# A change to a kernel

A Trainium2 kernel in raw Bass. Each change is traced through the code before it is run; then its result is given, and at the end why.

## The inputs

From the reference program:

~~~python
kernel_name = 'mk_xattn_ffn_d1_seqx_r2_228e2e'
~~~

The reference program's inputs, by name, type and shape:

~~~text
x: float32 [8, 1024, 1024]
ctx_2048: float32 [8, 64, 1024]
mask_BxS2_bk0: bool [8, 64]
L0_ffn_weight: float32 [1024, 1024]
L0_ffn_lora_A: float32 [8, 16, 1024]
L0_ffn_lora_B: float32 [8, 1024, 16]
L0_ffn_router_w: float32 [8, 1024]
~~~

## The kernel

This version passes the check below. Parts that the changes do not touch are left out, as marked.

~~~python
import concourse.bass as bass
from concourse import mybir
from contextlib import ExitStack
def xattn_lora_moe_kernel(
    nc: bass.Bass,
    x_in: bass.AP,
    xT_in: bass.AP,
    ctx_in: bass.AP,
    ctxT_in: bass.AP,
    mask_in: bass.AP,
    wT_in: bass.AP,
    bT_in: bass.AP,
    out: bass.AP,
):
    f32 = mybir.dt.float32
    f32r = mybir.dt.float32r
    u8 = mybir.dt.uint8
    u32 = mybir.dt.uint32
    ALU = mybir.AluOpType
    ACT = mybir.ActivationFunctionType
    AX = mybir.AxisListType
    P = 128
    NT, _, D = x_in.shape
    NB, M, _ = ctx_in.shape
    ER, O = bT_in.shape
    WC = wT_in.shape[2]
    LR = WC - O
    E = LR - ER
    R = ER // E
    C = D // P
    HC = C // 2
    H = 512
    TPB = NT // NB
    T2 = 2 * P
    XS = 4
    Q = 4
    QP = P // Q
    DQ = D // Q
    TS = 2
    QS = Q // TS
    EPS = 1e-5
    SCALING = 2.0
    SCALE = float(D) ** -0.5
    MASKED = 1e30
    assert D == 2 * H and O == 2 * H and M * 2 == P and ER == P and TPB % XS == 0
    SIDE = WC // 6 * 2
    W0 = O - 2 * SIDE
    GROUPS = [(0, W0 + LR), (W0 + LR, SIDE), (W0 + LR + SIDE, SIDE)]
    OUTS = [(0, W0), (W0, SIDE), (W0 + SIDE, SIDE)]
    G = len(GROUPS)
    WPARTS = 4
    CP = C // WPARTS
    LAST = (NB - 1, TPB - 1)
    def count(tile, per, more=0):
        b, j = tile
        return b * (TPB * per) + (j * per + more)
    def after(tile, n):
        return (tile[0], tile[1] + n)
    def exists(tile):
        return not isinstance(tile[0], int) or tile[0] * TPB + tile[1] < NT
    def slot(tile):
        return tile[1] % XS
    def pairs(tile, per, more=0):
# ... lines 64 to 66 left out
    with stack:
        def sb(name, shape, dt=f32):
            return stack.enter_context(nc.sbuf_tensor(name, shape, dt))
        def ps(name, shape):
            return stack.enter_context(nc.psum_tensor(name, shape, f32))
        def sem(name):
            return stack.enter_context(nc.semaphore(name))
# ... lines 74 to 81 left out
        ctx_raw = sb("ctx_raw", [P, D])
# ... lines 83 to 85 left out
        mask_raw = sb("mask_raw", [P, M], u8)
# ... lines 87 to 91 left out
        xn = sb("xn", [P, D])
# ... lines 93 to 98 left out
        xT2_hi = sb("xT2_hi", [P, 2, C, P], f32r)
        xT2_lo = sb("xT2_lo", [P, 2, C, P], f32r)
        ident = sb("ident", [P, P])
        one_dth = sb("one_dth", [P, P])
        iota8 = sb("iota8", [P, E])
        neg_half = sb("neg_half", [P, 1])
# ... lines 105 to 129 left out
        gate_num = sb("gate_num", [P, 1])
# ... lines 131 to 139 left out
        h_ps = ps("h_ps", [P, H])
        ro_ps = ps("ro_ps", [P, D])
        st_ps = ro_ps[:, 0:2 * M]
        et_ps = ro_ps[:, H:H + P]
        def base_bank(tile, g):
            return base_ps[g][tile[1] % len(base_ps[g])]
        def lr_ps(tile):
            return base_bank(tile, 0)[:, W0:W0 + LR]
        def half(t, i):
            return t[:, i * H:(i + 1) * H]
        def chunks(t, i):
            return t[:, i * HC:(i + 1) * HC, :].rearrange("p c n -> p (c n)")
        def w_columns(t, g):
            c0, n = GROUPS[g]
            return t[:, :, c0:c0 + n]
# ... lines 155 to 160 left out
        xT_loaded = [[sem(f"xT_loaded{k}_{i}") for i in range(2)] for k in range(2)]
        ctxT_loaded = sem("ctxT_loaded")
        ctxT_rest_loaded = sem("ctxT_rest_loaded")
        xT_rest_loaded = [sem(f"xT_rest_loaded{i}") for i in range(2)]
        x_rest_loaded = sem("x_rest_loaded")
        ctx_loaded = [sem(f"ctx_loaded{i}") for i in range(3)]
        w_loaded = [[sem(f"w_loaded{g}_{r}") for r in range(WPARTS)] for g in range(G)]
        b_loaded = sem("b_loaded")
        CONSTANTS = E + 4
        constants_ready = sem("constants_ready")
        ident_zeroed = sem("ident_zeroed")
        waits_alone = sem("waits_alone")
        w_hi_done = [sem(f"w_hi_done{g}") for g in range(G)]
        w_split = [[sem(f"w_split{g}_{r}") for r in range(WPARTS)] for g in range(G)]
        b_hi_done = sem("b_hi_done")
        b_split = sem("b_split")
        ctx_sum_done = sem("ctx_sum_done")
        ctx_mean_done = sem("ctx_mean_done")
        ctx_centred = sem("ctx_centred")
# ... lines 180 to 184 left out
        ln1_step = sem("ln1_step")
# ... lines 186 to 206 left out
        shift2_done = sem("shift2_done")
        xn_done = sem("xn_done")
        xq_loaded = sem("xq_loaded")
        x2T_done = sem("x2T_done")
        x2T_hi_done = sem("x2T_hi_done")
        x2T_split = sem("x2T_split")
# ... lines 213 to 220 left out
        FREE = 2 * G
        out_done = sem("out_done")
        block = stack.enter_context(nc.Block())
        def w_low(engine, g, r):
            engine.wait_ge(w_hi_done[g], r + 1)
            engine.tensor_tensor(w_part(w_lo, g, r), raw_part(g, r), w_part(w_hi, g, r).bitcast(f32),
                                 ALU.subtract).then_inc(w_split[g][r], 1)
# ... lines 228 to 232 left out
        def _(sp):
            def load_x(tile):
                b, j = tile
                sp.dma_start(x[:, slot(tile), :], x_in[b * TPB + j]).then_inc(x_loaded[slot(tile)], 16)
            def load_xT(tile):
                b, j = tile
                k = j // 2 % 2
                for i in range(2):
                    sp.dma_start(xT_raw[:, k, i], xT_in[b * TPB + (j + i)]).then_inc(xT_loaded[k][i], 16)
            def load_mask(b):
                sp.dma_start(mask_raw[:, :], mask_in[b].partition_broadcast(P)).then_inc(ctx_loaded[2], 16)
            def load_ctx(b):
                sp.dma_start(ctx_raw[0:M, :], ctx_in[b]).then_inc(ctx_loaded[0], 16)
                sp.dma_start(ctx_raw[M:P, :], ctx_in[b]).then_inc(ctx_loaded[1], 16)
            def load_w(g, r):
                sp.dma_start(raw_part(g, r), w_part(wT_in, g, r)).then_inc(w_loaded[g][r], 16)
            def load_ctxT(b):
                sp.dma_start(ctxT_raw[:, :, :], ctxT_in[b]).then_inc(ctxT_loaded, 16)
            def exchange(tile):
                sp.wait_ge(xn_done, count(tile, 1, 1))
                for a in range(Q):
                    sp.dma_start(xq[a * QP:(a + 1) * QP, :, :],
                                 xn[:, a * DQ:(a + 1) * DQ]).then_inc(xq_loaded, 16)
            sp.dma_start(ctxT_raw[:, 0:HC, :], ctxT_in[0][:, 0:HC, :]).then_inc(ctxT_loaded, 16)
            sp.dma_start(xT_raw[:, 0, 0, 0:HC, :], xT_in[0][:, 0:HC, :]).then_inc(xT_loaded[0][0], 16)
            sp.dma_start(x[:, 0, 0:H], x_in[0][:, 0:H]).then_inc(x_loaded[0], 16)
            load_mask(0)
            sp.dma_start(ctx_raw[0:M, :], ctx_in[0]).then_inc(ctx_loaded[0], 16)
            sp.dma_start(xT_raw[:, 0, 1, 0:HC, :], xT_in[1][:, 0:HC, :]).then_inc(xT_loaded[0][1], 16)
            for r in range(WPARTS):
                load_w(0, r)
            load_x((0, 1))
            for r in range(WPARTS):
                load_w(1, r)
            load_xT((0, 2))
            for r in range(WPARTS):
                sp.wait_ge(w_split[0][r], 1)
                load_w(2, r)
            load_x((0, 2))
            sp.dma_start(b_raw, bT_in).then_inc(b_loaded, 16)
            load_xT((0, 4))
            exchange((0, 1))
            sp.wait_ge(b_split, 1)
            load_x((0, 3))
            def step(tile):
                b, j = tile
                if exists(after(tile, 2)):
                    exchange(after(tile, 2))
                sp.wait_ge(out_done, count(tile, G, FREE + G))
                sp.dma_start(out[b * TPB + j], x[:, slot(tile), :]).then_inc(stored[slot(tile)], 16)
                if j % 2 == 0 and exists(after(tile, 6)):
                    sp.wait_ge(xT_split, pairs(after(tile, 2), 2, 2))
                    load_xT(after(tile, 6))
                if exists(after(tile, XS)):
                    sp.wait_ge(stored[slot(tile)], b * (16 * TPB // XS) + 16 * (j // XS + 1))
                    load_x(after(tile, XS))
                if j == 0 and exists((b, TPB)):
                    sp.wait_ge(ctx_split, b + 1)
                    sp.wait_ge(mask_step, b * 3 + 3)
                    load_ctx(b + 1)
                    load_mask(b + 1)
                    sp.wait_ge(ctx_centred, b + 1)
                    load_ctxT(b + 1)
            for j in range(TPB):
# ... lines 297 to 309 left out
        def _(pool):
            pool.memset(ident[:, :], 0.0).then_inc(ident_zeroed, 1)
            pool.wait_ge(ident_zeroed, 1)
            pool.affine_select(out=ident[:, :], in_=ident[:, :], compare_op=ALU.not_equal, fill=1.0,
                               base=0, pattern=[[-1, P]], channel_multiplier=1).then_inc(constants_ready, 1)
            for e in range(E):
                pool.memset(iota8[:, e:e + 1], float(e)).then_inc(constants_ready, 1)
            pool.memset(one_dth[:, :], 1.0 / D).then_inc(constants_ready, 1)
            pool.memset(neg_half[:, :], -0.5).then_inc(constants_ready, 1)
            pool.memset(eps_sum[:, :], EPS * D).then_inc(constants_ready, 1)
            pool.wait_ge(constants_ready, CONSTANTS)
            def norm1(tile):
                pool.wait_ge(ln1_step, count(tile, 2, 2))
                pool.tensor_tensor(var_eps1[:, :], sum_sq1[:, :], eps_sum[:, :], ALU.add).then_inc(var_eps1_done, 1)
                pool.wait_ge(var_eps1_done, count(tile, 1, 1))
                pool.tensor_tensor(rstd1[:, :], var_eps1[:, :], neg_half[:, :], ALU.pow).then_inc(rstd1_done, 1)
            def norm2(tile):
                pool.wait_ge(ln2_step, count(tile, 4, 4))
                pool.tensor_tensor(rstd2[:, :], var_eps2[:, :], neg_half[:, :], ALU.pow).then_inc(rstd2_done, 1)
                pool.wait_ge(neg_mean2_done, count(tile, 1, 1))
                pool.wait_ge(rstd2_done, count(tile, 1, 1))
                pool.tensor_tensor(shift2[:, :], neg_mean2[:, :], rstd2[:, :], ALU.mult).then_inc(shift2_done, 1)
            def step(tile):
                if exists(after(tile, 2)):
                    norm1(after(tile, 2))
                    norm2(after(tile, 2))
            norm1((0, 0))
            ctx_low(pool, 0)
            w_low(pool, 0, 0)
            norm2((0, 0))
            norm1((0, 1))
            w_low(pool, 0, 2)
            w_low(pool, 0, 3)
            pool.wait_ge(w_split[1][0], 1)
            w_low(pool, 1, 1)
            norm2((0, 1))
            pool.wait_ge(w_split[2][1], 1)
            w_low(pool, 2, 2)
            for j in range(TPB):
                step((0, j))
            with pool.Fori(1, NB - 1) as b:
                for j in range(TPB):
                    step((b, j))
            for j in range(TPB):
                step((NB - 1, j))
        @block.scalar
        def _(act):
            def ctxT_high(b):
                act.wait_ge(ctx_centred, b + 1)
                act.copy(ctxT[:, :, 0:M], ctxT_centred[:, :, :]).then_inc(ctxT_hi_done, 1)
            def ctx_high(b):
                act.wait_ge(ctx_loaded[0], b * 16 + 16)
                act.wait_ge(ctx_loaded[1], b * 16 + 16)
                act.wait_ge(readout_done, count((b, 0), 2))
                act.copy(ctx_hi[:, :], ctx_raw[:, :]).then_inc(ctx_hi_done, 1)
            def norm1_mean(tile):
                b, j = tile
                xs = x[:, slot(tile), :]
                junk = x2T[:, :, :].rearrange("p c n -> p (c n)")
                act.wait_ge(x_loaded[slot(tile)], b * (16 * TPB // XS) + 16 * (j // XS + 1))
                if isinstance(b, int) and tile == (0, 0):
                    act.wait_ge(x_rest_loaded, 16)
                act.wait_ge(rstd1_done, count(tile, 1))
                if not isinstance(b, int) or b > 0 or j > 1:
                    act.wait_ge(x2T_split, count(tile, 2, -2))
                act.activation(junk, xs, ACT.Identity, scale=-1.0 / D, accum_out=neg_mean1[:, :]).then_inc(ln1_step, 1)
            def norm1_squares(tile):
                xs = x[:, slot(tile), :]
                junk = x2T[:, :, :].rearrange("p c n -> p (c n)")
                act.wait_ge(ln1_step, count(tile, 2, 1))
                act.activation(junk, xs, ACT.Square, bias=neg_mean1[:, :], accum_out=sum_sq1[:, :]).then_inc(ln1_step, 1)
            def xT_high(tile, i):
                b, j = tile
                k = j // 2 % 2
                act.wait_ge(xT_loaded[k][i], b * (16 * TPB // 4) + 16 * (j // 4 + 1))
                if isinstance(b, int) and tile == (0, 0):
                    act.wait_ge(xT_rest_loaded[i], 16)
                act.wait_ge(sT_done, pairs(tile, 1))
                act.copy(xT_hi[:, i], xT_raw[:, k, i]).then_inc(xT_hi_done, 1)
            def sT_copy(tile):
                act.wait_ge(sT_done, pairs(tile, 1, 1))
                act.wait_ge(scores_done, count(tile, 1))
                act.copy(sT[:, :], s_ps[:, 0:T2]).then_inc(sT_copied, 1)
            def softmax_exp(tile):
                act.wait_ge(softmax_step, count(tile, 5, 3))
                act.wait_ge(e_split_done, count(tile, 1))
                act.wait_ge(x1_done, count(tile, 2))
                act.wait_ge(eT_done, count(tile, 1))
                act.activation(e_all[:, :], s_all[:, :], ACT.Exp, bias=neg_max[:, :],
                               accum_out=e_sum[:, :]).then_inc(exp_done, 1)
                act.activation(e_split[:, 0:M], s_all[:, :], ACT.Exp, bias=neg_max[:, :]).then_inc(exp_done, 1)
            def eT_copy(tile):
                act.wait_ge(eT_done, count(tile, 1, 1))
                act.wait_ge(readout_done, count(tile, 2))
                act.copy(eT[:, :], et_ps).then_inc(eT_copied, 1)
            def norm2(tile):
                act.wait_ge(shift2_done, count(tile, 1, 1))
                act.wait_ge(x2T_done, count(tile, TS))
                act.activation(xn[:, :], x[:, slot(tile), :], ACT.Identity, bias=shift2[:, :],
                               scale=rstd2[:, :]).then_inc(xn_done, 1)
            def x2T_high(tile):
                act.wait_ge(x2T_done, count(tile, TS, TS))
                for i in range(2):
                    act.copy(chunks(xT2_hi[:, tile[1] % 2], i), chunks(x2T, i)).then_inc(x2T_hi_done, 1)
            def gate_exp(tile):
                act.wait_ge(router_step, count(tile, 7, 1))
                act.activation(gate_num[:, :], top8[:, 0:1], ACT.Exp, bias=top8[:, 1:2],
                               scale=-1.0).then_inc(gate_exp_done, 1)
            def hT_high(tile):
                act.wait_ge(hT_done, count(tile, 1, 1))
                act.copy(hT_hi[:, :], h_ps[:, 0:P]).then_inc(hT_hi_done, 1)
            def first_sT_copy():
                act.wait_ge(first_sT_done, 1)
                act.copy(sT[:, 0:P], s_ps[:, 0:P]).then_inc(first_sT_copied, 1)
            def second_sT_copy():
                act.wait_ge(sT_done, 1)
                act.copy(sT[:, P:T2], s_ps[:, P:T2]).then_inc(sT_copied, 1)
            def first_norm2():
                act.wait_ge(shift2_done, 1)
                for i, done in enumerate([first_xn_half, xn_done]):
                    act.activation(half(xn, i).rearrange("p (c a n) -> p a c n", a=Q, n=QP),
                                   x[:, 0, :].rearrange("p (a c n) -> p a c n", a=Q, n=QP)[:, :, i * HC:(i + 1) * HC],
                                   ACT.Identity, bias=shift2[:, :], scale=rstd2[:, :]).then_inc(done, 1)
            def first_x2T_high():
                for i in range(2):
                    act.wait_ge(x2T_done, i + 1)
                    act.copy(chunks(xT2_hi[:, 0], i), base_bank((0, 0), 1 + i)[:, :]).then_inc(x2T_hi_done, 1)
            def b_high():
                act.wait_ge(b_loaded, 16)
                act.copy(b_hi[:, :], b_raw).then_inc(b_hi_done, 1)
            def w_high(g, r):
                act.wait_ge(w_loaded[g][r], 16)
                act.copy(w_part(w_hi, g, r), raw_part(g, r)).then_inc(w_hi_done[g], 1)
            def step(tile):
                b, j = tile
# ... lines 445 to 465 left out
                    eT_copy(nxt2)
                if exists(nxt):
                    x2T_high(nxt)
            act.dma_start(ctxT_raw[:, HC:C, :], ctxT_in[0][:, HC:C, :]).then_inc(ctxT_rest_loaded, 16)
            act.dma_start(xT_raw[:, 0, 0, HC:C, :], xT_in[0][:, HC:C, :]).then_inc(xT_rest_loaded[0], 16)
            act.dma_start(x[:, 0, H:D], x_in[0][:, H:D]).then_inc(x_rest_loaded, 16)
            act.dma_start(ctx_raw[M:P, :], ctx_in[0]).then_inc(ctx_loaded[1], 16)
            act.dma_start(xT_raw[:, 0, 1, HC:C, :], xT_in[1][:, HC:C, :]).then_inc(xT_rest_loaded[1], 16)
            xT_high((0, 0), 0)
            ctxT_high(0)
            norm1_mean((0, 0))
            norm1_squares((0, 0))
            ctx_high(0)
            first_sT_copy()
            xT_high((0, 0), 1)
            softmax_exp((0, 0))
            eT_copy((0, 0))
            for r in range(WPARTS):
                w_high(0, r)
            second_sT_copy()
            first_norm2()
            first_x2T_high()
            for r in range(2):
                w_high(1, r)
            softmax_exp((0, 1))
            for r in range(2, WPARTS):
                w_high(1, r)
            eT_copy((0, 1))
            for i in range(2):
                xT_high((0, 2), i)
            for r in range(3):
                w_high(2, r)
            norm2((0, 1))
            gate_exp((0, 0))
            w_high(2, 3)
            norm1_mean((0, 2))
            norm1_squares((0, 2))
            b_high()
            hT_high((0, 0))
            sT_copy((0, 2))
            x2T_high((0, 1))
            softmax_exp((0, 2))
            eT_copy((0, 2))
            gate_exp((0, 1))
            for i in range(2):
                xT_high((0, 4), i)
            norm2((0, 2))
            norm1_mean((0, 3))
            norm1_squares((0, 3))
            softmax_exp((0, 3))
            hT_high((0, 1))
            eT_copy((0, 3))
            x2T_high((0, 2))
            for j in range(2, TPB):
                step((0, j))
            with act.Fori(1, NB - 1) as b:
                for j in range(TPB):
                    step((b, j))
            for j in range(TPB):
                step((NB - 1, j))
        @block.vector
        def _(dve):
            def mask(b):
                dve.wait_ge(ctx_loaded[2], b * 16 + 16)
                dve.tensor_copy(mask_f[:, :], mask_raw[:, :]).then_inc(mask_step, 1)
                dve.wait_ge(mask_step, b * 3 + 1)
                dve.tensor_scalar(mask_bias[:, :], mask_f[:, :], -1.0, MASKED, ALU.add, ALU.mult)\
                   .then_inc(mask_step, 1)
                dve.reduce_max(any_valid[:, :], mask_f[:, :], AX.X).then_inc(mask_step, 1)
            def ctx_sum_chunks(b):
# ... lines 536 to 540 left out
            def ctx_centre(b):
                dve.wait_ge(ctx_mean_done, b + 1)
                dve.tensor_tensor(ctxT_centred[:, :, :], ctxT_raw[:, :, :],
                                  h_ps[:, P:P + M].unsqueeze(1).to_broadcast([P, C, M]),
                                  ALU.subtract).then_inc(ctx_centred, 1)
            def ctxT_low(b):
                dve.wait_ge(ctxT_hi_done, b + 1)
                dve.tensor_tensor(ctxT[:, :, M:2 * M], ctxT_centred[:, :, :], ctxT[:, :, 0:M].bitcast(f32),
                                  ALU.subtract).then_inc(ctxT_split, 1)
            def first_norm1_stats():
                dve.wait_ge(x_loaded[1], 16)
                for i in range(2):
                    dve.bn_stats(first_stats1[:, 6 * i:6 * i + 6], half(x[:, 1, :], i)).then_inc(first_ln1_step, 1)
                dve.wait_ge(first_ln1_step, 2)
                dve.sem_inc(waits_alone, 1)
                dve.bn_aggr(first_mean_var1[:, :], first_stats1[:, :]).then_inc(first_ln1_step, 1)
                dve.wait_ge(first_ln1_step, 3)
                dve.wait_ge(var_eps1_done, 1)
                dve.tensor_scalar(sum_sq1[:, :], first_mean_var1[:, 1:2], float(D), None, ALU.mult).then_inc(ln1_step, 2)
            def first_x2T_low():
                for i in range(2):
                    dve.wait_ge(x2T_hi_done, i + 1)
                    dve.tensor_tensor(chunks(xT2_lo[:, 0], i), base_bank((0, 0), 1 + i)[:, :],
                                      chunks(xT2_hi[:, 0], i).bitcast(f32), ALU.subtract).then_inc(x2T_split, 1)
            def b_low():
                dve.wait_ge(b_hi_done, 1)
                dve.tensor_tensor(b_lo[:, :], b_raw, b_hi[:, :].bitcast(f32), ALU.subtract).then_inc(b_split, 1)
            def xT_low(tile, i):
                dve.wait_ge(xT_hi_done, pairs(tile, 2, i + 1))
                dve.tensor_tensor(xT_lo[:, i], xT_raw[:, tile[1] // 2 % 2, i], xT_hi[:, i].bitcast(f32),
                                  ALU.subtract).then_inc(xT_split, 1)
            def softmax_scores(tile):
                b, j = tile
                if j % TPB == 0:
                    dve.wait_ge(mask_step, b * 3 + (j // TPB * 3 + 3))
                dve.wait_ge(rstd1_done, count(tile, 1, 1))
                dve.wait_ge(scores_done, count(tile, 1, 1))
                dve.scalar_tensor_tensor(out=s_part[:, :], in0=st_ps[:, M:2 * M], scalar=rstd1[:, :],
                                         in1=mask_bias[:, :], op0=ALU.mult, op1=ALU.add).then_inc(softmax_step, 1)
                dve.wait_ge(softmax_step, count(tile, 5, 1))
                dve.scalar_tensor_tensor(out=s_all[:, :], in0=st_ps[:, 0:M], scalar=rstd1[:, :],
                                         in1=s_part[:, :], op0=ALU.mult, op1=ALU.add).then_inc(softmax_step, 1)
                dve.wait_ge(softmax_step, count(tile, 5, 2))
                dve.tensor_reduce(out=neg_max[:, :], in_=s_all[:, :], axis=AX.X, op=ALU.max,
                                  negate=True).then_inc(softmax_step, 1)
            def softmax_split(tile):
                dve.wait_ge(exp_done, count(tile, 2, 2))
                dve.tensor_tensor(e_split[:, M:2 * M], e_all[:, :], e_split[:, 0:M].bitcast(f32),
                                  ALU.subtract).then_inc(e_split_done, 1)
                dve.reciprocal(e_inv[:, :], e_sum[:, :]).then_inc(softmax_step, 1)
                dve.wait_ge(softmax_step, count(tile, 5, 4))
                dve.tensor_tensor(e_scale[:, :], e_inv[:, :], any_valid[:, :], ALU.mult).then_inc(softmax_step, 1)
            def add_readout(tile):
                dve.wait_ge(softmax_step, count(tile, 5, 5))
                for i in range(2):
                    xh = half(x[:, slot(tile), :], i)
                    dve.wait_ge(readout_done, count(tile, 2, i + 1))
                    dve.scalar_tensor_tensor(out=xh, in0=half(ro_ps, i), scalar=e_scale[:, :], in1=xh,
                                             op0=ALU.mult, op1=ALU.add).then_inc(x1_done, 1)
            def norm2_stats(tile):
                dve.wait_ge(x1_done, count(tile, 2, 2))
                for i in range(2):
                    dve.bn_stats(stats2[:, 6 * i:6 * i + 6], half(x[:, slot(tile), :], i)).then_inc(ln2_step, 1)
                dve.wait_ge(ln2_step, count(tile, 4, 2))
                dve.sem_inc(waits_alone, 1)
                dve.bn_aggr(mean_var2[:, :], stats2[:, :]).then_inc(ln2_step, 1)
                dve.wait_ge(ln2_step, count(tile, 4, 3))
                dve.tensor_scalar(var_eps2[:, :], mean_var2[:, 1:2], EPS, None, ALU.add).then_inc(ln2_step, 1)
                dve.tensor_scalar(neg_mean2[:, :], mean_var2[:, 0:1], -1.0, None, ALU.mult).then_inc(neg_mean2_done, 1)
            def x2_transposes(tile, i):
                dve.wait_ge(xq_loaded, count(tile, 16 * Q))
                out_ = x2T[:, :, :].rearrange("p c (n g) -> p g c n", g=Q)
                dve.transpose(out_[:, i * QS:(i + 1) * QS],
                              xq[:, i * QS:(i + 1) * QS, :].rearrange("p g (c n) -> p g c n", n=QP)).then_inc(x2T_done, 1)
            def x2T_low(tile):
                k = tile[1] % 2
                for i in range(2):
                    dve.wait_ge(x2T_hi_done, count(tile, 2, i + 1))
                    dve.tensor_tensor(chunks(xT2_lo[:, k], i), chunks(x2T, i), chunks(xT2_hi[:, k], i).bitcast(f32),
                                      ALU.subtract).then_inc(x2T_split, 1)
            def router_top(tile):
                logits = lr_ps(tile)[:, ER:LR]
                dve.wait_ge(lr_done, count(tile, 1, 1))
                dve.sem_inc(waits_alone, 1)
                dve.max(top8[:, :], logits).then_inc(router_step, 1)
                dve.wait_ge(router_step, count(tile, 7, 1))
                dve.sem_inc(waits_alone, 1)
                dve.max_index(top8_at[:, :], top8[:, :], logits).then_inc(router_step, 1)
                dve.wait_ge(router_step, count(tile, 7, 2))
                dve.tensor_copy(top2_at[:, :], top8_at[:, 0:2]).then_inc(router_step, 1)
            def router_gate(tile):
                dve.wait_ge(gate_exp_done, count(tile, 1, 1))
                dve.tensor_scalar(gate_den[:, :], gate_num[:, :], 1.0, 1.0 / SCALING, ALU.add, ALU.mult)\
                   .then_inc(router_step, 1)
                dve.wait_ge(router_step, count(tile, 7, 4))
                dve.reciprocal(gate_inv[:, :], gate_den[:, :]).then_inc(router_step, 1)
                dve.tensor_scalar(gate_b[:, :], iota8[:, :], top2_at[:, 1:2], gate_num[:, :], ALU.is_equal, ALU.mult)\
                   .then_inc(router_step, 1)
                dve.wait_ge(router_step, count(tile, 7, 6))
                dve.scalar_tensor_tensor(out=w_dense[:, :], in0=iota8[:, :], scalar=top2_at[:, 0:1], in1=gate_b[:, :],
                                         op0=ALU.is_equal, op1=ALU.add).then_inc(router_step, 1)
                dve.wait_ge(router_step, count(tile, 7, 7))
                dve.scalar_tensor_tensor(out=h[:, :].rearrange("p (e r) -> p e r", r=R),
                                         in0=lr_ps(tile)[:, 0:ER].rearrange("p (e r) -> p e r", r=R),
                                         scalar=gate_inv[:, :],
                                         in1=w_dense[:, :].unsqueeze(2).to_broadcast([P, E, R]),
                                         op0=ALU.mult, op1=ALU.mult).then_inc(h_done, 1)
            def hT_low(tile):
                dve.wait_ge(hT_hi_done, count(tile, 1, 1))
                dve.tensor_tensor(hT_lo[:, :], h_ps[:, 0:P], hT_hi[:, :].bitcast(f32),
                                  ALU.subtract).then_inc(hT_split, 1)
# ... lines 652 to 687 left out
            def add_bases(tile):
                for g in range(G):
                    add_base(tile, g)
            dve.sem_inc(out_done, FREE)
            dve.wait_ge(constants_ready, CONSTANTS)
            ctx_sum_chunks(0)
            ctx_centre(0)
# ... lines 695 to 698 left out
            softmax_split((0, 0))
            xT_low((0, 0), 1)
            add_readout((0, 0))
            norm2_stats((0, 0))
            first_norm1_stats()
            w_low(dve, 0, 1)
            first_x2T_low()
            softmax_scores((0, 1))
            softmax_split((0, 1))
            w_low(dve, 1, 0)
            add_readout((0, 1))
            norm2_stats((0, 1))
            w_low(dve, 1, 2)
            w_low(dve, 1, 3)
            router_top((0, 0))
            router_gate((0, 0))
            for i in range(2):
                xT_low((0, 2), i)
            w_low(dve, 2, 0)
            w_low(dve, 2, 1)
            dve.wait_ge(ln1_step, count((0, 2), 2, 2))
            for i in range(TS):
                x2_transposes((0, 1), i)
            w_low(dve, 2, 3)
            hT_low((0, 0))
            b_low()
            x2T_low((0, 1))
            softmax_scores((0, 2))
            softmax_split((0, 2))
            add_bases((0, 0))
            router_top((0, 1))
            add_readout((0, 2))
            norm2_stats((0, 2))
            router_gate((0, 1))
            softmax_scores((0, 3))
            softmax_split((0, 3))
            hT_low((0, 1))
            for i in range(TS):
                x2_transposes((0, 2), i)
            x2T_low((0, 2))
            for i in range(2):
                xT_low((0, 4), i)
            add_readout((0, 3))
            norm2_stats((0, 3))
            add_bases((0, 1))
            for b in range(NB):
                for j in range(2 if b == 0 else 0, TPB):
                    step((b, j))
                    add_bases((b, j))
        @block.tensor
        def _(pe):
# ... lines 750 to 753 left out
            def ctx_mean(b):
                pe.wait_ge(ctx_sum_done, b + 1)
                pe.matmul(h_ps[:, P:P + M], one_dth[:, :], ctx_sum[:, :], start=True, stop=True).then_inc(ctx_mean_done, 1)
            def first_scores(i):
                pe.wait_ge(xT_split, i + 1)
                cols = s_ps[:, i * P:(i + 1) * P]
                for c in range(C):
                    pe.matmul(cols, ctxT[:, c, :], xT_hi[:, i, c, :], start=(c == 0), stop=False)
                    mm = pe.matmul(cols, ctxT[:, c, :], xT_lo[:, i, c, :], start=False, stop=(c == C - 1))
                mm.then_inc(first_sT_done if i == 0 else sT_done, 1)
            def pair_scores(tile):
                b, j = tile
                if j % TPB == 0:
                    pe.wait_ge(ctxT_split, b + j // TPB + 1)
                pe.wait_ge(xT_split, pairs(tile, 2, 2))
                for c in range(C):
                    pe.matmul(s_ps[:, 0:T2], ctxT[:, c, :], xT_hi[:, :, c, :], start=(c == 0), stop=False)
                    mm = pe.matmul(s_ps[:, 0:T2], ctxT[:, c, :], xT_lo[:, :, c, :], start=False, stop=(c == C - 1))
                mm.then_inc(sT_done, 1)
            def first_x2_transposes():
                for i, done in enumerate([first_xn_half, xn_done]):
                    pe.wait_ge(done, 1)
                    for c in range(HC):
                        k = (i * HC + c) * P
                        mm = pe.transpose(base_bank((0, 0), 1 + i)[:, c * P:(c + 1) * P], xn[:, k:k + P], ident[:, :])
                    mm.then_inc(x2T_done, 1)
            def warm(n):
                for _ in range(n):
                    pe.matmul(base_bank((0, 1), 0)[:, 0:P], ident[:, :], ident[:, :], start=True, stop=True)
            def scores(tile):
                k = tile[1] % 2
                pe.wait_ge(sT_copied, pairs(tile, 1, 1))
                pe.wait_ge(x1_done, count(tile, 2))
                pe.transpose(st_ps, sT[:, k * P:(k + 1) * P], ident[:, :]).then_inc(scores_done, 1)
            def e_transpose(tile):
                pe.wait_ge(e_split_done, count(tile, 1, 1))
                pe.transpose(et_ps, e_split[:, :].bitcast(f32), ident[:, :]).then_inc(eT_done, 1)
            def readout(tile):
                b, j = tile
                if j % TPB == 0:
                    pe.wait_ge(ctx_split, b + j // TPB + 1)
                pe.wait_ge(eT_copied, count(tile, 1, 1))
                for i in range(2):
                    pe.matmul(half(ro_ps, i), eT[:, :], half(ctx_hi, i), start=True, stop=False)
                    pe.matmul(half(ro_ps, i), eT[:, :], half(ctx_lo, i), start=False, stop=True)\
                      .then_inc(readout_done, 1)
            def base(tile, g, chunks_):
                k = tile[1] % 2
                ps_ = base_bank(tile, g)[:, 0:GROUPS[g][1]]
                if chunks_[0] == 0:
                    pe.wait_ge(out_done, count(tile, G, FREE - len(base_ps[g]) * G + g + 1))
                for c in chunks_:
                    if g == 0 and c % HC == 0:
                        pe.wait_ge(x2T_split, count(tile, 2, c // HC + 1))
                    mm = three(ps_, xT2_hi[:, k, c, :], xT2_lo[:, k, c, :], w_columns(w_hi, g)[:, c, :],
                               w_columns(w_lo, g)[:, c, :], c == 0, g == 0 and c == C - 1)
                if g == 0 and c == C - 1:
                    mm.then_inc(lr_done, 1)
            def first_base(g, product, chunks_):
                ps_ = base_bank((0, 0), g)[:, 0:GROUPS[g][1]]
                for c in chunks_:
                    if product == 0 and c % CP == 0:
                        pe.wait_ge(w_hi_done[g], c // CP + 1)
                    if product == 2 and c % CP == 0:
                        pe.wait_ge(w_split[g][c // CP], 1)
                    if g == 0 and c % HC == 0 and product == 0:
                        pe.wait_ge(x2T_hi_done, c // HC + 1)
                    if g == 0 and c % HC == 0 and product == 1:
                        pe.wait_ge(x2T_split, c // HC + 1)
                    a = xT2_lo if product == 1 else xT2_hi
                    w = w_lo if product == 2 else w_hi
                    mm = pe.matmul(ps_, a[:, 0, c, :], w_columns(w, g)[:, c, :], start=(product == 0 and c == 0),
                                   stop=(g == 0 and product == 2 and c == C - 1))
                if g == 0 and product == 2 and c == C - 1:
                    mm.then_inc(lr_done, 1)
            def h_transpose(tile):
                pe.wait_ge(h_done, count(tile, 1, 1))
                pe.transpose(h_ps[:, 0:P], h[:, :], ident[:, :]).then_inc(hT_done, 1)
            def lora_second(tile, g):
                o0, n = OUTS[g]
                if isinstance(tile[0], int) and tile == (0, 0):
                    pe.wait_ge(b_split, 1)
                pe.wait_ge(hT_split, count(tile, 1, 1))
                three(base_bank(tile, g)[:, 0:n], hT_hi[:, :], hT_lo[:, :], b_hi[:, o0:o0 + n], b_lo[:, o0:o0 + n],
                      False, True, again=(g == 0)).then_inc(base_done, 1)
            def step(tile):
                b, j = tile
                nxt2 = after(tile, 2)
                base(tile, 0, range(C))
                if j == TPB - 3 and exists((b, TPB)):
                    ctx_mean(b + 1)
                if j % 2 == 0 and exists(nxt2):
                    pair_scores(nxt2)
                base(tile, 1, range(4))
                if exists(nxt2):
                    scores(nxt2)
                base(tile, 1, range(4, C))
                if j == TPB - 3 and exists((b, TPB)):
                    pe.wait_ge(ctx_centred, b + 2)
                base(tile, 2, range(1))
                h_transpose(tile)
                base(tile, 2, range(1, 3))
                if exists(nxt2):
                    e_transpose(nxt2)
                base(tile, 2, range(3, 5))
                if exists(nxt2):
                    readout(nxt2)
                base(tile, 2, range(5, C))
                for g in range(G):
                    lora_second(tile, g)
            pe.wait_ge(constants_ready, CONSTANTS)
            warm(5)
            ctx_mean(0)
            warm(5)
            pe.wait_ge(ctxT_split, 1)
            first_scores(0)
            warm(1)
            pe.wait_ge(first_sT_copied, 1)
            pe.transpose(st_ps, sT[:, 0:P], ident[:, :]).then_inc(scores_done, 1)
            warm(5)
            e_transpose((0, 0))
            warm(1)
            readout((0, 0))
            first_scores(1)
            warm(2)
            scores((0, 1))
            warm(5)
            first_x2_transposes()
            first_base(0, 0, range(C))
            first_base(0, 1, range(C))
            first_base(0, 2, range(HC))
            e_transpose((0, 1))
            first_base(0, 2, range(HC, C))
            readout((0, 1))
            for product in range(3):
                first_base(1, product, range(C))
            first_base(2, 0, range(C))
            h_transpose((0, 0))
            first_base(2, 1, range(C))
            pair_scores((0, 2))
            first_base(2, 2, range(HC))
            scores((0, 2))
            first_base(2, 2, range(HC, C))
            for g in range(G):
                lora_second((0, 0), g)
            base((0, 1), 0, range(HC))
            e_transpose((0, 2))
            base((0, 1), 0, range(HC, C))
            readout((0, 2))
            base((0, 1), 1, range(C))
            scores((0, 3))
            base((0, 1), 2, range(3))
            h_transpose((0, 1))
            base((0, 1), 2, range(3, 6))
            e_transpose((0, 3))
            base((0, 1), 2, range(6, C))
            readout((0, 3))
            for g in range(G):
                lora_second((0, 1), g)
            for j in range(2, TPB):
                step((0, j))
            with pe.Fori(1, NB - 1) as b:
# ... lines 916 to 928 left out
def kernel(x, ctx_2048, mask_BxS2_bk0, L0_ffn_weight, L0_ffn_lora_A, L0_ffn_lora_B, L0_ffn_router_w):
# ... lines 930 to 933 left out
    P = 128
# ... lines 935 to 943 left out
    B, S, D = x.shape
    E, R, _ = lora_a.shape
    O = weight.shape[0]
# ... lines 947 to 957 left out
    args = [nc.dram_tensor(f"in_{n}", a.shape, mb.dt.from_np(a.dtype), kind="ExternalInput").ap()
            for n, a in arrays.items()]
    out = nc.dram_tensor("out", (B * S // P, P, O), mb.dt.float32, kind="ExternalOutput").ap()
# ... lines 961 to 964 left out
~~~

## The check

Each version is built for the chip and then run in the instruction-level simulator with its race detector on. The run must end, and the outputs must be finite and agree with the reference within bounds. A version can fail by a data race, a semaphore race, a deadlock, NaN or inf, wrong values, a read of memory that it has not written, or a refusal by the build. The simulator fills memory that was never written with NaN and refuses most reads of bytes that still belong to an earlier tile.

## Change 1, to the kernel above

~~~diff
--- before.py
+++ after.py
@@ -145,6 +145,10 @@
             return base_ps[g][tile[1] % len(base_ps[g])]
         def lr_ps(tile):
             return base_bank(tile, 0)[:, W0:W0 + LR]
+        def first_x2T(tile, i):
+            if tile == (0, 0):
+                return base_bank(tile, 1 + i)[:, :]
+            return base_bank(tile, 0)[:, :] if i == 0 else h_ps[:, :]
         def half(t, i):
             return t[:, i * H:(i + 1) * H]
         def chunks(t, i):
@@ -164,12 +168,14 @@
         xT_rest_loaded = [sem(f"xT_rest_loaded{i}") for i in range(2)]
         x_rest_loaded = sem("x_rest_loaded")
         ctx_loaded = [sem(f"ctx_loaded{i}") for i in range(3)]
+        first_ctx_loaded = [sem(f"first_ctx_loaded{i}") for i in range(3)]
         w_loaded = [[sem(f"w_loaded{g}_{r}") for r in range(WPARTS)] for g in range(G)]
         b_loaded = sem("b_loaded")
         CONSTANTS = E + 4
         constants_ready = sem("constants_ready")
         ident_zeroed = sem("ident_zeroed")
         waits_alone = sem("waits_alone")
+        tables_loaded = sem("tables_loaded")
         w_hi_done = [sem(f"w_hi_done{g}") for g in range(G)]
         w_split = [[sem(f"w_split{g}_{r}") for r in range(WPARTS)] for g in range(G)]
         b_hi_done = sem("b_hi_done")
@@ -256,8 +262,6 @@
             sp.dma_start(ctxT_raw[:, 0:HC, :], ctxT_in[0][:, 0:HC, :]).then_inc(ctxT_loaded, 16)
             sp.dma_start(xT_raw[:, 0, 0, 0:HC, :], xT_in[0][:, 0:HC, :]).then_inc(xT_loaded[0][0], 16)
             sp.dma_start(x[:, 0, 0:H], x_in[0][:, 0:H]).then_inc(x_loaded[0], 16)
-            load_mask(0)
-            sp.dma_start(ctx_raw[0:M, :], ctx_in[0]).then_inc(ctx_loaded[0], 16)
             sp.dma_start(xT_raw[:, 0, 1, 0:HC, :], xT_in[1][:, 0:HC, :]).then_inc(xT_loaded[0][1], 16)
             for r in range(WPARTS):
                 load_w(0, r)
@@ -271,7 +275,6 @@
             load_x((0, 2))
             sp.dma_start(b_raw, bT_in).then_inc(b_loaded, 16)
             load_xT((0, 4))
-            exchange((0, 1))
             sp.wait_ge(b_split, 1)
             load_x((0, 3))
             def step(tile):
@@ -333,6 +336,10 @@
                 if exists(after(tile, 2)):
                     norm1(after(tile, 2))
                     norm2(after(tile, 2))
+            pool.dma_start(mask_raw[:, :], mask_in[0].partition_broadcast(P)).then_inc(first_ctx_loaded[2], 16)
+            pool.wait_ge(xT_loaded[0][0], 16)
+            pool.dma_start(ctx_raw[0:M, :], ctx_in[0]).then_inc(first_ctx_loaded[0], 16)
+            pool.dma_start(ctx_raw[M:P, :], ctx_in[0]).then_inc(first_ctx_loaded[1], 16)
             norm1((0, 0))
             ctx_low(pool, 0)
             w_low(pool, 0, 0)
@@ -343,9 +350,13 @@
             pool.wait_ge(w_split[1][0], 1)
             w_low(pool, 1, 1)
             norm2((0, 1))
-            pool.wait_ge(w_split[2][1], 1)
-            w_low(pool, 2, 2)
-            for j in range(TPB):
+            pool.wait_ge(x2T_hi_done, 3)
+            w_low(pool, 2, 0)
+            norm1((0, 2))
+            norm1((0, 3))
+            norm2((0, 2))
+            norm2((0, 3))
+            for j in range(2, TPB):
                 step((0, j))
             with pool.Fori(1, NB - 1) as b:
                 for j in range(TPB):
@@ -358,8 +369,12 @@
                 act.wait_ge(ctx_centred, b + 1)
                 act.copy(ctxT[:, :, 0:M], ctxT_centred[:, :, :]).then_inc(ctxT_hi_done, 1)
             def ctx_high(b):
-                act.wait_ge(ctx_loaded[0], b * 16 + 16)
-                act.wait_ge(ctx_loaded[1], b * 16 + 16)
+                if isinstance(b, int) and b == 0:
+                    act.wait_ge(first_ctx_loaded[0], 16)
+                    act.wait_ge(first_ctx_loaded[1], 16)
+                else:
+                    act.wait_ge(ctx_loaded[0], b * 16)
+                    act.wait_ge(ctx_loaded[1], b * 16)
                 act.wait_ge(readout_done, count((b, 0), 2))
                 act.copy(ctx_hi[:, :], ctx_raw[:, :]).then_inc(ctx_hi_done, 1)
             def norm1_mean(tile):
@@ -424,16 +439,17 @@
             def second_sT_copy():
                 act.wait_ge(sT_done, 1)
                 act.copy(sT[:, P:T2], s_ps[:, P:T2]).then_inc(sT_copied, 1)
-            def first_norm2():
-                act.wait_ge(shift2_done, 1)
+            def first_norm2(tile):
+                act.wait_ge(shift2_done, count(tile, 1, 1))
+                act.wait_ge(x2T_done, count(tile, TS))
                 for i, done in enumerate([first_xn_half, xn_done]):
                     act.activation(half(xn, i).rearrange("p (c a n) -> p a c n", a=Q, n=QP),
-                                   x[:, 0, :].rearrange("p (a c n) -> p a c n", a=Q, n=QP)[:, :, i * HC:(i + 1) * HC],
+                                   x[:, slot(tile), :].rearrange("p (a c n) -> p a c n", a=Q, n=QP)[:, :, i * HC:(i + 1) * HC],
                                    ACT.Identity, bias=shift2[:, :], scale=rstd2[:, :]).then_inc(done, 1)
-            def first_x2T_high():
+            def first_x2T_high(tile):
                 for i in range(2):
-                    act.wait_ge(x2T_done, i + 1)
-                    act.copy(chunks(xT2_hi[:, 0], i), base_bank((0, 0), 1 + i)[:, :]).then_inc(x2T_hi_done, 1)
+                    act.wait_ge(x2T_done, count(tile, TS, i + 1))
+                    act.copy(chunks(xT2_hi[:, tile[1]], i), first_x2T(tile, i)).then_inc(x2T_hi_done, 1)
             def b_high():
                 act.wait_ge(b_loaded, 16)
                 act.copy(b_hi[:, :], b_raw).then_inc(b_hi_done, 1)
@@ -469,8 +485,9 @@
             act.dma_start(ctxT_raw[:, HC:C, :], ctxT_in[0][:, HC:C, :]).then_inc(ctxT_rest_loaded, 16)
             act.dma_start(xT_raw[:, 0, 0, HC:C, :], xT_in[0][:, HC:C, :]).then_inc(xT_rest_loaded[0], 16)
             act.dma_start(x[:, 0, H:D], x_in[0][:, H:D]).then_inc(x_rest_loaded, 16)
-            act.dma_start(ctx_raw[M:P, :], ctx_in[0]).then_inc(ctx_loaded[1], 16)
             act.dma_start(xT_raw[:, 0, 1, HC:C, :], xT_in[1][:, HC:C, :]).then_inc(xT_rest_loaded[1], 16)
+            act.wait_ge(constants_ready, CONSTANTS)
+            act.copy(gate_num[:, :], neg_half[:, :]).then_inc(tables_loaded, 1)
             xT_high((0, 0), 0)
             ctxT_high(0)
             norm1_mean((0, 0))
@@ -483,8 +500,8 @@
             for r in range(WPARTS):
                 w_high(0, r)
             second_sT_copy()
-            first_norm2()
-            first_x2T_high()
+            first_norm2((0, 0))
+            first_x2T_high((0, 0))
             for r in range(2):
                 w_high(1, r)
             softmax_exp((0, 1))
@@ -495,23 +512,23 @@
                 xT_high((0, 2), i)
             for r in range(3):
                 w_high(2, r)
-            norm2((0, 1))
+            first_norm2((0, 1))
+            w_high(2, 3)
+            first_x2T_high((0, 1))
             gate_exp((0, 0))
-            w_high(2, 3)
             norm1_mean((0, 2))
             norm1_squares((0, 2))
+            sT_copy((0, 2))
             b_high()
+            softmax_exp((0, 2))
             hT_high((0, 0))
-            sT_copy((0, 2))
-            x2T_high((0, 1))
-            softmax_exp((0, 2))
             eT_copy((0, 2))
             gate_exp((0, 1))
             for i in range(2):
                 xT_high((0, 4), i)
-            norm2((0, 2))
             norm1_mean((0, 3))
             norm1_squares((0, 3))
+            norm2((0, 2))
             softmax_exp((0, 3))
             hT_high((0, 1))
             eT_copy((0, 3))
@@ -526,7 +543,10 @@
         @block.vector
         def _(dve):
             def mask(b):
-                dve.wait_ge(ctx_loaded[2], b * 16 + 16)
+                if b == 0:
+                    dve.wait_ge(first_ctx_loaded[2], 16)
+                else:
+                    dve.wait_ge(ctx_loaded[2], b * 16)
                 dve.tensor_copy(mask_f[:, :], mask_raw[:, :]).then_inc(mask_step, 1)
                 dve.wait_ge(mask_step, b * 3 + 1)
                 dve.tensor_scalar(mask_bias[:, :], mask_f[:, :], -1.0, MASKED, ALU.add, ALU.mult)\
@@ -557,11 +577,11 @@
                 dve.wait_ge(first_ln1_step, 3)
                 dve.wait_ge(var_eps1_done, 1)
                 dve.tensor_scalar(sum_sq1[:, :], first_mean_var1[:, 1:2], float(D), None, ALU.mult).then_inc(ln1_step, 2)
-            def first_x2T_low():
+            def first_x2T_low(tile):
                 for i in range(2):
-                    dve.wait_ge(x2T_hi_done, i + 1)
-                    dve.tensor_tensor(chunks(xT2_lo[:, 0], i), base_bank((0, 0), 1 + i)[:, :],
-                                      chunks(xT2_hi[:, 0], i).bitcast(f32), ALU.subtract).then_inc(x2T_split, 1)
+                    dve.wait_ge(x2T_hi_done, count(tile, 2, i + 1))
+                    dve.tensor_tensor(chunks(xT2_lo[:, tile[1]], i), first_x2T(tile, i),
+                                      chunks(xT2_hi[:, tile[1]], i).bitcast(f32), ALU.subtract).then_inc(x2T_split, 1)
             def b_low():
                 dve.wait_ge(b_hi_done, 1)
                 dve.tensor_tensor(b_lo[:, :], b_raw, b_hi[:, :].bitcast(f32), ALU.subtract).then_inc(b_split, 1)
@@ -608,7 +628,7 @@
                 dve.tensor_scalar(var_eps2[:, :], mean_var2[:, 1:2], EPS, None, ALU.add).then_inc(ln2_step, 1)
                 dve.tensor_scalar(neg_mean2[:, :], mean_var2[:, 0:1], -1.0, None, ALU.mult).then_inc(neg_mean2_done, 1)
             def x2_transposes(tile, i):
-                dve.wait_ge(xq_loaded, count(tile, 16 * Q))
+                dve.wait_ge(xq_loaded, count(tile, 16 * Q, -16 * Q))
                 out_ = x2T[:, :, :].rearrange("p c (n g) -> p g c n", g=Q)
                 dve.transpose(out_[:, i * QS:(i + 1) * QS],
                               xq[:, i * QS:(i + 1) * QS, :].rearrange("p g (c n) -> p g c n", n=QP)).then_inc(x2T_done, 1)
@@ -702,7 +722,7 @@
             norm2_stats((0, 0))
             first_norm1_stats()
             w_low(dve, 0, 1)
-            first_x2T_low()
+            first_x2T_low((0, 0))
             softmax_scores((0, 1))
             softmax_split((0, 1))
             w_low(dve, 1, 0)
@@ -710,34 +730,31 @@
             norm2_stats((0, 1))
             w_low(dve, 1, 2)
             w_low(dve, 1, 3)
+            for i in range(2):
+                xT_low((0, 2), i)
+            first_x2T_low((0, 1))
             router_top((0, 0))
             router_gate((0, 0))
-            for i in range(2):
-                xT_low((0, 2), i)
-            w_low(dve, 2, 0)
             w_low(dve, 2, 1)
-            dve.wait_ge(ln1_step, count((0, 2), 2, 2))
-            for i in range(TS):
-                x2_transposes((0, 1), i)
+            softmax_scores((0, 2))
+            w_low(dve, 2, 2)
+            softmax_split((0, 2))
             w_low(dve, 2, 3)
             hT_low((0, 0))
             b_low()
-            x2T_low((0, 1))
-            softmax_scores((0, 2))
-            softmax_split((0, 2))
+            add_readout((0, 2))
+            norm2_stats((0, 2))
             add_bases((0, 0))
             router_top((0, 1))
-            add_readout((0, 2))
-            norm2_stats((0, 2))
             router_gate((0, 1))
             softmax_scores((0, 3))
             softmax_split((0, 3))
             hT_low((0, 1))
+            for i in range(2):
+                xT_low((0, 4), i)
             for i in range(TS):
                 x2_transposes((0, 2), i)
             x2T_low((0, 2))
-            for i in range(2):
-                xT_low((0, 4), i)
             add_readout((0, 3))
             norm2_stats((0, 3))
             add_bases((0, 1))
@@ -770,12 +787,12 @@
                     pe.matmul(s_ps[:, 0:T2], ctxT[:, c, :], xT_hi[:, :, c, :], start=(c == 0), stop=False)
                     mm = pe.matmul(s_ps[:, 0:T2], ctxT[:, c, :], xT_lo[:, :, c, :], start=False, stop=(c == C - 1))
                 mm.then_inc(sT_done, 1)
-            def first_x2_transposes():
+            def first_x2_transposes(tile):
                 for i, done in enumerate([first_xn_half, xn_done]):
-                    pe.wait_ge(done, 1)
+                    pe.wait_ge(done, count(tile, 1, 1))
                     for c in range(HC):
                         k = (i * HC + c) * P
-                        mm = pe.transpose(base_bank((0, 0), 1 + i)[:, c * P:(c + 1) * P], xn[:, k:k + P], ident[:, :])
+                        mm = pe.transpose(first_x2T(tile, i)[:, c * P:(c + 1) * P], xn[:, k:k + P], ident[:, :])
                     mm.then_inc(x2T_done, 1)
             def warm(n):
                 for _ in range(n):
@@ -862,23 +879,23 @@
                 for g in range(G):
                     lora_second(tile, g)
             pe.wait_ge(constants_ready, CONSTANTS)
-            warm(5)
+            warm(6)
             ctx_mean(0)
-            warm(5)
+            warm(6)
             pe.wait_ge(ctxT_split, 1)
             first_scores(0)
             warm(1)
             pe.wait_ge(first_sT_copied, 1)
             pe.transpose(st_ps, sT[:, 0:P], ident[:, :]).then_inc(scores_done, 1)
-            warm(5)
+            warm(6)
             e_transpose((0, 0))
             warm(1)
             readout((0, 0))
             first_scores(1)
             warm(2)
             scores((0, 1))
-            warm(5)
-            first_x2_transposes()
+            warm(6)
+            first_x2_transposes((0, 0))
             first_base(0, 0, range(C))
             first_base(0, 1, range(C))
             first_base(0, 2, range(HC))
@@ -887,26 +904,28 @@
             readout((0, 1))
             for product in range(3):
                 first_base(1, product, range(C))
-            first_base(2, 0, range(C))
+            for product in range(2):
+                first_base(2, product, range(C))
+            first_x2_transposes((0, 1))
+            pair_scores((0, 2))
+            base((0, 1), 0, range(HC))
+            scores((0, 2))
+            base((0, 1), 0, range(HC, 6))
             h_transpose((0, 0))
-            first_base(2, 1, range(C))
-            pair_scores((0, 2))
-            first_base(2, 2, range(HC))
-            scores((0, 2))
-            first_base(2, 2, range(HC, C))
+            base((0, 1), 0, range(6, C))
+            first_base(2, 2, range(2))
+            e_transpose((0, 2))
+            first_base(2, 2, range(2, C))
+            readout((0, 2))
             for g in range(G):
                 lora_second((0, 0), g)
-            base((0, 1), 0, range(HC))
-            e_transpose((0, 2))
-            base((0, 1), 0, range(HC, C))
-            readout((0, 2))
             base((0, 1), 1, range(C))
             scores((0, 3))
             base((0, 1), 2, range(3))
             h_transpose((0, 1))
-            base((0, 1), 2, range(3, 6))
+            base((0, 1), 2, range(3, 5))
             e_transpose((0, 3))
-            base((0, 1), 2, range(6, C))
+            base((0, 1), 2, range(5, C))
             readout((0, 3))
             for g in range(G):
                 lora_second((0, 1), g)
~~~

### Trace

**1. Hunks in order.**
- `first_x2T`: (0,0) uses group banks 1 and 2, (0,1) uses `base_bank((0,1),0)` and `h_ps`.
- New semaphores: `first_ctx_loaded[0..2]`, `tables_loaded`.
- SP: the batch-0 mask and ctx loads and `exchange((0,1))` go.
- Pool: three DMAs, `w_low(2,0)` instead of `w_low(2,2)`, norms of tiles 2 and 3 regrouped, loop from 2.
- ACT: `ctx_high` waits, `first_norm2(tile)`, `first_x2T_high(tile)`, a ctx DMA removed, a copy into `gate_num`, new order.
- DVE: `mask` waits, `first_x2T_low(tile)`, `xq_loaded` shifted by -64, new order.
- PE: transposes of (0,1), `base((0,1),0)` before `first_base(2,2)`, longer warms.

**2. Who fills `ctx_raw` and `mask_raw`?** Pool loads all three pieces and increments `first_ctx_loaded` by 16 each. `ctx_high(0)` waits on [0] and [1], and `mask(0)` on [2]. Batch 1 is now the first user of `ctx_loaded`, whose value is then 16, and the waits are `b * 16` = 16. For batch 2 they are 32 and 32. A Fori value plus one is no int, so it takes the else branch, as it should. `ctx_low` is left out; its waits cannot be seen.

**3. Is `pool.wait_ge(xT_loaded[0][0], 16)` ambiguous?** The second incrementer is `load_xT((0, 4))`. SP issues it after `w_split[0][0]`, which Pool increments in `w_low(pool, 0, 0)`, after this wait. No other increment can meet it.

**4. `gate_num`.** The copy reads `neg_half` after `constants_ready` 12 (1 + 8 + 3). `gate_exp((0, 0))` overwrites it later on ACT, with no wait naming `tables_loaded`. Is that ordered? `gate_exp` waits for `router_step` 1, which follows `lr_done`, which follows `x2T_hi_done` from ACT copies issued after this copy. The Trainium skill's PSUM page calls ScalarE's queue strict FIFO; its vector engine page warns that adjacent dependent operations may read stale data. Here nothing reads the first value, and many completed ACT instructions lie between the writes. The order rests on ACT finishing in order, so a small doubt stays.

**5. `xn` for tile (0,1).** `first_norm2((0,1))` waits `shift2_done` 2 and `x2T_done` 2, so the transposes of tile 0 have finished reading `xn`. It raises `first_xn_half` to 2 and `xn_done` to 2; PE waits for 2 on each. The columns are permuted to (c a n): chunk c, row a*32+n holds d = a*256 + c*32 + n. The quadrant exchange gives the same rows, so the weights match. `norm2((0,2))` waits `x2T_done` 4, given by PE's transposes.

**6. `x2T_done` with two producers.** PE gives 1..4. DVE gives 5 and 6 after `xq_loaded` 64, hence after `xn_done` 3, hence after ACT's wait for 4. The increments cannot mix.

**7. `xq_loaded`.** `exchange((0,2))` is now first: 4 × 16 = 64. The wait for (0,2) is 2*64-64 = 64. For (1,0) it is TPB*64-64, and TPB-1 exchanges have been made. For the last tile the same offset holds. `exchange((0,3))` waits `xn_done` 4, after `x2T_done` 6, so `xq` is free.

**8. Bank `base_bank((0,1),0)`.** Its allocation is left out. `FREE - len(base_ps[g]) * G` allows several per group, and eight banks less `h_ps`, two of `ro_ps` and `s_ps` leave four; 2+1+1 fits. Warm matmuls write it earlier on PE. ACT reads it after `x2T_done` 3 and DVE after `x2T_hi_done` 3. `base((0,1),0)` starts there after `x2T_split` 3. Its `out_done` wait is 3+6-6+1 = 4, against 6 present. No two engines meet in it.

**9. `h_ps`.** The second half fills all 512 columns. The earlier reader `ctx_centre` finished before PE's `ctxT_split` wait. The next writer is `h_transpose((0, 0))`. Could it overwrite before DVE reads? PE first runs `base((0, 1), 0, range(HC, 6))`, which at c = 4 waits `x2T_split` 4, DVE's last read; ACT's read came before through `x2T_hi_done` 4. This closes.

**10. Junk in `x2T`.** The removed wait on `ln1_step` protected DVE's write for (0,1), also removed. For (0,2), DVE first passes `softmax_scores((0,3))`, which waits `rstd1_done` 4, so ACT's squares of (0,3) are complete. `norm1_mean((0,3))` waits `x2T_split` 4, and for tile 4 waits 6.

**11. Scalars of the norms.** Pool's `norm1((0,3))` overwrites `rstd1`, read by `softmax_scores((0,2))`. It waits `ln1_step` 8; ACT gives that after `softmax_exp((0,2))`, which waited `softmax_step` 13. `norm2_stats((0,2))` overwrites `var_eps2` and `neg_mean2`; DVE had waited `x2T_hi_done` 4, after `shift2_done` 2. `norm2((0,3))` needs `ln2_step` 16, given after `x2_transposes((0,2))`, so ACT's use of `rstd2` and `shift2` is over. Pool steps from j = 2 cover tile 4 onward; none is skipped.

**12. Deadlock.**
- PE's `first_base(2,0)` needs `w_hi_done[2]` 4; ACT does `w_high(2,3)` before `first_x2T_high((0,1))`, so PE gets through to the transposes.
- - `first_norm2((0,1))` needs Pool's `norm2((0,1))`.
- ACT's copies then release DVE's lows, the router, and Pool's wait for 3.
- `scores((0,2))` needs `sT_copied` 2; ACT's `sT_copy` needs `pair_scores`, which needs `xT_split` 4. DVE does those before `first_x2T_low((0,1))`.
- `first_base(2,2,range(2))` needs Pool's `w_low(2,0)`. `e_transpose((0,2))` needs `softmax_split`, after DVE's `w_low(2,2)`. The remaining chunks need `w_low(2,3)`, next on DVE.
- `add_readout((0,2))` needs `readout((0,2))`, which PE runs before `lora_second((0,0))`.
- `base((0,1),1)` needs `out_done` 8, i.e. `add_bases((0,0))`, whose LoRA parts precede it on PE.
- `norm1_mean((0,3))` needs slot 3, loaded after `b_split`; DVE's `b_low` precedes its wait on tile 3.
- `norm2((0,2))` needs Pool past `norm1((0,3))`, and ACT issues those squares first.
No cycle is seen.

**13. Reuse of `xT2_hi[:,0]`.** `x2T_high((0,2))` waits `x2T_done` 6. DVE gives it after `add_bases((0,0))`, hence after `first_base(2,2)` and the LoRA matmuls. `xT2_lo` follows the same chain. Weight splits: group 2 parts 0 (Pool), 1, 2, 3 (DVE), each once.

**14. `xT_low((0,4))` moved up.** ACT's `xT_high((0,4))` waited `sT_done` 2, so `pair_scores((0,2))` has finished with `xT_lo`. `raw_part` and its possible aliases are left out; no moved write is seen to hit them.

**15. Weighing.** Every count and reuse closes. The riskiest new access is PE's write of tile (0,1)'s half into `h_ps`, closed by `pe.wait_ge(x2T_split, count(tile, 2, c // HC + 1))` at c = 4. What remains is the `gate_num` rewrite and the hidden lines. The forecast is a pass.

Verdict before the run: it passes the check (chance of passing: 84 in 100).

### Result

The version passed the check. It also gave the right result on a Trainium2 chip.

## Why change 1 passed

A near version failed with a data race:

~~~text
RaceCondition: Single-core race (core 0)
WRITE(ctx_raw) without proper synchronization with prior op WRITE(ctx_raw) that updates ctx_loaded1 to 16, but this WRITE only waited on ctx_loaded1 >= 0. Both are SDMA packets (numbered per (queue, engine) ring, over the whole run, in the order their producers registered them): prior is packets on HWDGE queue of Activation (qActDynamicHW) engines 0,1,2,3,4,5,6,7,8,9,10,11,12,13,14,15 (#3 on engine 0); current is packets on SWDGE queue 0 (qPoolDynamic) engines 0,1,2,3,4,5,6,7,8,9,10,11,12,13,14,15 (#2 on engine 0): different DMA queues, and nothing but a waited semaphore orders packets across  [cut]
[cut]
~~~

From that version to this one (the hunks that bear on the fault; one other is left out):

~~~diff
--- before.py
+++ after.py
@@ -169,4 +169,5 @@
         x_rest_loaded = sem("x_rest_loaded")
         ctx_loaded = [sem(f"ctx_loaded{i}") for i in range(3)]
+        first_ctx_loaded = [sem(f"first_ctx_loaded{i}") for i in range(3)]
         w_loaded = [[sem(f"w_loaded{g}_{r}") for r in range(WPARTS)] for g in range(G)]
         b_loaded = sem("b_loaded")
@@ -336,8 +337,8 @@
                     norm1(after(tile, 2))
                     norm2(after(tile, 2))
-            pool.dma_start(mask_raw[:, :], mask_in[0].partition_broadcast(P)).then_inc(ctx_loaded[2], 16)
+            pool.dma_start(mask_raw[:, :], mask_in[0].partition_broadcast(P)).then_inc(first_ctx_loaded[2], 16)
             pool.wait_ge(xT_loaded[0][0], 16)
-            pool.dma_start(ctx_raw[0:M, :], ctx_in[0]).then_inc(ctx_loaded[0], 16)
-            pool.dma_start(ctx_raw[M:P, :], ctx_in[0]).then_inc(ctx_loaded[1], 16)
+            pool.dma_start(ctx_raw[0:M, :], ctx_in[0]).then_inc(first_ctx_loaded[0], 16)
+            pool.dma_start(ctx_raw[M:P, :], ctx_in[0]).then_inc(first_ctx_loaded[1], 16)
             norm1((0, 0))
             ctx_low(pool, 0)
@@ -369,6 +370,10 @@
                 act.copy(ctxT[:, :, 0:M], ctxT_centred[:, :, :]).then_inc(ctxT_hi_done, 1)
             def ctx_high(b):
-                act.wait_ge(ctx_loaded[0], b * 16 + 16)
-                act.wait_ge(ctx_loaded[1], b * 16 + 16)
+                if isinstance(b, int) and b == 0:
+                    act.wait_ge(first_ctx_loaded[0], 16)
+                    act.wait_ge(first_ctx_loaded[1], 16)
+                else:
+                    act.wait_ge(ctx_loaded[0], b * 16)
+                    act.wait_ge(ctx_loaded[1], b * 16)
                 act.wait_ge(readout_done, count((b, 0), 2))
                 act.copy(ctx_hi[:, :], ctx_raw[:, :]).then_inc(ctx_hi_done, 1)
@@ -481,5 +486,4 @@
             act.dma_start(xT_raw[:, 0, 0, HC:C, :], xT_in[0][:, HC:C, :]).then_inc(xT_rest_loaded[0], 16)
             act.dma_start(x[:, 0, H:D], x_in[0][:, H:D]).then_inc(x_rest_loaded, 16)
-            act.dma_start(ctx_raw[M:P, :], ctx_in[0]).then_inc(ctx_loaded[1], 16)
             act.dma_start(xT_raw[:, 0, 1, HC:C, :], xT_in[1][:, HC:C, :]).then_inc(xT_rest_loaded[1], 16)
             act.wait_ge(constants_ready, CONSTANTS)
~~~

The tightest spot is batch 0's fill of `ctx_raw`. In the passing version Pool alone writes `ctx_raw[M:P, :]` for batch 0, raising `first_ctx_loaded[1]` to 16. ACT's `ctx_high(0)` waits for that 16 before reading. The ACT line `act.dma_start(ctx_raw[M:P, :], ctx_in[0]).then_inc(ctx_loaded[1], 16)` is gone.

The near version kept that line beside Pool's DMA into the same rows, both incrementing `ctx_loaded[1]`. The message names the pair: the Activation-queue write that updates `ctx_loaded1` to 16, and the Pool-queue write that waited only for 0. Pool's wait on `xT_loaded[0][0]` says nothing about ACT's DMA.

The deciding rule is in the message ("nothing but a waited semaphore orders packets across" queues). The DMA skill page agrees that for DMAs on different queues, as here, the ordering a kernel author has is the completion semaphore. Deleting the ACT DMA removes the second writer.

The new semaphores give batch 0 its own count, so `ctx_loaded` starts with batch 1 and `ctx_high` waits `b * 16`. A rename that kept the ACT DMA would leave two unordered writers (not run).

Elsewhere, PE's `h_transpose((0, 0))` into `h_ps` follows chunk 4 of `base((0, 1), 0, range(HC, 6))`, which waits `x2T_split` 4, after DVE's last read.

The trace in hindsight. The forecast was right. Step 2 decided the ctx load by naming Pool as the filler with its own semaphores. Step 1 noted the removed ACT DMA, but no step tested whether a second queue still wrote `ctx_raw`, the near version's fault.

Recounted: `x2T_split` 4 in step 9, `xq_loaded` 64 in step 7, `out_done` 4 against 6 in step 8 and `softmax_step` 13 in step 11 all hold.

Step 8 guessed the hidden bank split 2+1+1. Step 4 took E as 8 from the name `iota8`, steps 12 and 14 took pair counts from the left-out `pairs`, and steps 2 and 14 left `ctx_low` and `raw_part` open. The pass found no fault in the `gate_num` rewrite under the checker, and the chip run gave the right result.

To carry over. When a first load moves to another engine's DMA queue, check that the old queue's DMA into the same bytes is removed, and that every wait counts only the loads that still increment its semaphore.
